# A change to a kernel

A Trainium2 kernel in raw Bass for eight cores. Each change is traced through the code before it is run; then its result is given, and at the end why.

## The inputs

From the reference program:

~~~python
kernel_name = 'mk_seq_postln_d4_jaxref_r8_f7c715'
~~~

The reference program's inputs, by name, type and shape, before any split over the cores:

~~~text
L0_attn_x: float32 [4, 512, 128]
L0_attn_W_in: float32 [128, 512]
L0_attn_b_in: float32 [512]
L0_attn_conv_w: float32 [256, 1, 4]
L0_attn_conv_b: float32 [256]
L0_attn_A: float32 [256, 16]
L0_attn_C: float32 [256, 16]
L0_attn_Dp: float32 [256]
L0_attn_W_out: float32 [256, 128]
L0_attn_b_out: float32 [128]
L0_ffn_router_w: float32 [128, 8]
L0_ffn_router_bias: float32 []
L0_ffn_gate_w: float32 [8, 128, 64]
L0_ffn_up_w: float32 [8, 128, 64]
L0_ffn_down_w: float32 [8, 64, 128]
L0_ffn_s_gate_w: float32 [128, 256]
L0_ffn_s_up_w: float32 [128, 256]
L0_ffn_s_down_w: float32 [256, 128]
L1_attn_w_in: float32 [128, 128]
L1_attn_w_out: float32 [128, 128]
L1_attn_w_gate: float32 [128, 128]
L1_attn_b_gate: float32 [128]
L1_attn_log_decay: float32 [64]
L1_attn_frequency: float32 [64]
L1_attn_coupling: float32 [4, 16, 16]
L1_attn_w_mlp1: float32 [512, 128]
L1_attn_b_mlp1: float32 [512]
L1_attn_w_mlp2: float32 [128, 512]
L1_attn_b_mlp2: float32 [128]
L1_attn_ln1_g: float32 [128]
L1_attn_ln1_b: float32 [128]
L1_attn_ln2_g: float32 [128]
L1_attn_ln2_b: float32 [128]
L1_ffn_W_fc: float32 [512, 128]
L1_ffn_ln_w: float32 [512]
L1_ffn_ln_b: float32 [512]
L1_ffn_W_proj: float32 [128, 512]
L2_attn_wq: float32 [1024, 128]
L2_attn_bq: float32 [1024]
L2_attn_wk: float32 [1024, 128]
L2_attn_bk: float32 [1024]
L2_attn_wv: float32 [1024, 128]
L2_attn_bv: float32 [1024]
L2_attn_wo: float32 [128, 1024]
L2_attn_bo: float32 [128]
L2_ffn_W1: float32 [128, 512]
L2_ffn_b1: float32 [512]
L2_ffn_W2: float32 [512, 128]
L2_ffn_b2: float32 [128]
L3_attn_Wq: float32 [128, 128]
L3_attn_bq: float32 [128]
L3_attn_Wk: float32 [128, 128]
L3_attn_bk: float32 [128]
L3_attn_Wv: float32 [128, 128]
L3_attn_bv: float32 [128]
L3_attn_Wo: float32 [128, 128]
L3_attn_bo: float32 [128]
L3_attn_Wfc: float32 [128, 128]
L3_attn_bfc: float32 [128]
L3_attn_proj: float32 [16, 8]
L3_ffn_Wqkv: float32 [6, 128, 3072]
L3_ffn_q_scale: float32 [6, 64]
L3_ffn_k_scale: float32 [6, 64]
L3_ffn_Wo: float32 [6, 1024, 128]
L3_ffn_ln_g: float32 [6, 128]
L3_ffn_ln_b: float32 [6, 128]
L3_ffn_W1: float32 [6, 128, 682]
L3_ffn_b1: float32 [6, 682]
L3_ffn_W2: float32 [6, 341, 128]
L3_ffn_b2: float32 [6, 128]
~~~

## The kernel

This version passes the check below. Parts that the changes do not touch are left out, as marked.

~~~python
from contextlib import ExitStack, contextmanager
from functools import partial
import numpy as np
import concourse.bass as bass
from concourse import mybir
F32 = mybir.dt.float32
BF16 = mybir.dt.bfloat16
I32 = mybir.dt.int32
ALU = mybir.AluOpType
ACT = mybir.ActivationFunctionType
AX_X = mybir.AxisListType.X
ds = bass.ds
P = 128
CORES, BATCHES = 8, 4
SHARED = CORES // BATCHES
B, L, D = 1, 512, 128
# ... lines 17 to 42 stand in the diff
        self.r = sb("norm_sum", [P, NT, D])
        self.stats = sb("norm_stats", [P, NT, 6])
        self.moments = sb("norm_moments", [P, NT, 2])
        self.veps = sb("norm_veps", [P, NT])
        self.rstd = sb("norm_rstd", [P, NT])
WARM_START, WARM_MIX, WARM_CHECK, WARM_EXPERTS, WARM_NORM, WARM_GATE, WARM_LAYERS = 9, 2, 4, 16, 8, 18, 12
# ... lines 49 to 57 left out
def pool_rstd(e, s, nb, half, eps=LN_EPS, round_=0):
    for i, (first, end) in enumerate(ROOTS):
        tiles, n = slice(first, end), len(ROOTS) * round_ + i + 1
        e.wait_ge(s["moments_ready"], NT * round_ + end)
        e.tensor_scalar(nb.veps[:, tiles], nb.moments[:, tiles, 1], eps, None, ALU.add).then_inc(s["eps_added"], 1)
        e.wait_ge(s["eps_added"], n)
        e.tensor_tensor(nb.rstd[:, tiles], nb.veps[:, tiles], half.to_broadcast([P, end - first]), ALU.pow).then_inc(s["rstd_ready"], 1)
def vector_normalize(e, s, nb, value, out, round_=0, signal=None):
    for i, (first, end) in enumerate(ROOTS):
        e.wait_ge(s["rstd_ready"], len(ROOTS) * round_ + i + 1)
        for t in range(first, end):
# ... lines 69 to 71 left out
E0 = 256
NS = 16
TAPS = 4
SCAN_STEPS = 8
NEWTON_STEPS = 7
CHECKED = NEWTON_STEPS - 2
NEWTON_TOLERANCE = 4e-6
ROWS = 32
PARTS0 = P // ROWS
STEPS0 = L // PARTS0
EC = E0 // P
def recurrence_stage(nc, ps, x_dram, xT_dram, x_all, W, C, CE, half, nb, next_xT, zeros, eg, ternary, ident_bf, mask_bf):
    with ExitStack() as ctx:
        sbl = lambda n, shape, dtype=F32: ctx.enter_context(nc.sbuf_tensor(n, shape, dtype))
        xT = sbl("r_xT", [P, TAPS - 1 + L])
        mixed = sbl("r_mixed", [P, EC, TAPS, ROWS])
        mix = sbl("r_mix", [P, TAPS * ROWS])
        tap_bias = sbl("r_tap_bias", [P, EC, TAPS])
        bias = sbl("r_bias", [P, EC, TAPS - 1 + STEPS0])
        taps = sbl("r_taps", [P, EC, TAPS])
        skip_bias = sbl("r_skip_bias", [P, EC])
        diagonal = sbl("r_diagonal", [P, EC, TAPS, P])
        down = sbl("r_down", [P, P])
        u_first = sbl("r_u_first", [P, 1])
        xp = sbl("r_xp", [P, EC, TAPS - 1 + L])
        sig = sbl("r_sig", [P, EC, L])
        y = sbl("r_y", [P, EC, L])
        xb = sbl("r_x_biased", [P, NT, D])
        h = sbl("r_h", [P, 1 + STEPS0])
        arg, fun, square, slope, residual, step, spare = (
            sbl(f"r_newton_{n}", [P, STEPS0]) for n in ("arg", "fun", "square", "slope", "residual", "step", "spare"))
        norm2, small = sbl("r_newton_norm2", [P, 1]), sbl("r_newton_small", [P, 1])
# ... lines 104 to 126 stand in the diff
                e.wait_ge(s["w_rest"], 16)
                e.wait_ge(s["early_loaded"], 16)
            @block.tensor
# ... lines 130 to 142 stand in the diff
                    if k == 0:
                        e.wait_ge(s["down_ready"], 1)
                        e.wait_ge(s["h_ready"], 1)
                    else:
                        e.wait_ge(s["step_ready"], k)
                    end = h[:, STEPS0:] if k == 0 else step[:, STEPS0 - 1:]
                    e.matmul(starts, down[:], end, start=(k == 0), stop=True, skip_group_check=True).then_inc(s["start_ready"], 1)
                e.wait_ge(s["zeros_ready"], 1)
                keep_warm(e, zeros, ps[7], WARM_START)
                e.wait_ge(s["w_loaded"], 16)
                e.wait_ge(s["mixed_ready"], 1)
                for c in range(EC):
                    mm = e.matmul(ps[6][:, 0:TAPS * ROWS], W["L0_W_in_turned"][:, c * P:(c + 1) * P],
                                  mixed[:, c].rearrange("p k n -> p (k n)"), start=(c == 0), stop=(c == EC - 1))
                mm.then_inc(s["mix_psum"], 1)
                keep_warm(e, zeros, ps[7], WARM_MIX)
                e.wait_ge(s["x_pad_zero"], 1)
                e.wait_ge(s["xT_loaded"], 16)
                e.wait_ge(s["mix_ready"], 1)
                for j in range(PARTS0):
                    for k in range(TAPS):
                        e.matmul(u[ROWS * j:ROWS * (j + 1)], mix[:, ROWS * k:ROWS * (k + 1)], xT[:, STEPS0 * j + k:STEPS0 * (j + 1) + k],
                                 start=(k == 0), stop=False, skip_group_check=True)
                e.wait_ge(s["bias_ready"], 1)
                for j in range(PARTS0):
                    first = 0 if j == 0 else TAPS - 1
                    for c in range(EC):
                        mm = e.matmul(u[ROWS * j:ROWS * (j + 1)], W["L0_A"][:, ROWS * c:ROWS * (c + 1)], bias[:, c, first:first + STEPS0],
# ... lines 171 to 191 stand in the diff
                    for j in range(PARTS0):
                        mm = e.matmul(y_psum(c, j), W["L0_CT"][ROWS * j:ROWS * (j + 1), c * P:(c + 1) * P], h[ROWS * j:ROWS * (j + 1), 1:],
                                      start=False, stop=True, skip_group_check=True)
                        if c == EC - 1:
                            mm.then_inc(s["ch_psum"], 1)
                for t in range(NT):
                    e.wait_ge(s["y_ready"], EC * (t + 1))
                    for c in range(EC):
                        mm = e.matmul(out[t], y[:, c, t * P:(t + 1) * P], W["L0_W_out"][:, c * P:(c + 1) * P], start=(c == 0),
                                      stop=(c == EC - 1))
# ... lines 202 to 207 left out
            def _(e):
                e.memset(zeros[:], 0.0).then_inc(s["zeros_ready"], 1)
                e.memset(xT[:, 0:TAPS - 1], 0.0).then_inc(s["x_pad_zero"], 1)
                e.memset(xp[:, :, 0:TAPS - 1], 0.0).then_inc(s["xp_pad_zero"], 1)
                e.memset(h[:, 0:1], 0.0).then_inc(s["h_zero"], 1)
                e.wait_ge(s["w_loaded"], 16)
                all_taps = [P, EC, TAPS, ROWS]
# ... lines 215 to 223 stand in the diff
                e.tensor_copy(u_first[:], u[:, 0:1]).then_inc(s["u_copied"], 1)
                e.wait_ge(s["u_copied"], 1)
                for k in range(NEWTON_STEPS):
                    e.wait_ge(s["start_ready"], k + 1)
                    e.tensor_tensor(arg[:, 0:1], u_first[:], starts, ALU.add).then_inc(s["arg_ready"], 1)
                    if k:
# ... lines 230 to 247 stand in the diff
                e.wait_ge(s["step_ready"], NEWTON_STEPS)
                e.tensor_tensor(h[:, 1:], h[:, 1:], step[:], ALU.add).then_inc(s["h_ready"], 1)
                e.wait_ge(s["skip_bias_ready"], 1)
                e.wait_ge(s["sig_ready"], EC)
                for j in range(PARTS0):
                    e.wait_ge(s["ch_psum"], j + 1)
                    for c in range(EC):
                        part = slice(STEPS0 * j, STEPS0 * (j + 1))
# ... lines 256 to 261 left out
            def _(e):
                def biased(c):
                    e.wait_ge(s["xp_psum"], c + 1)
                    e.activation(xp[:, c, TAPS - 1:], ps[3 + c][:], ACT.Identity, bias=W["L0_b_in"][:, c:c + 1]).then_inc(s["xp_ready"], 1)
                def opened(c):
                    e.wait_ge(s["z_psum"], c + 1)
                    e.activation(sig[:, c], ps[6 + c][:], ACT.Sigmoid, bias=W["L0_b_in"][:, EC + c:EC + c + 1]).then_inc(s["sig_ready"], 1)
                e.preload_act_table_set("sigmoid_and_others")
                e.wait_ge(s["w_loaded"], 16)
                e.activation(powers.mag[:], W["L1_log_decay"], ACT.Sigmoid).then_inc(s["mag_ready"], 1)
                e.preload_act_table_set("trig_and_small")
                e.wait_ge(s["mix_psum"], 1)
                e.activation(mix[:], ps[6][:, 0:TAPS * ROWS], ACT.Copy).then_inc(s["mix_ready"], 1)
                scalar_sines(e, s, powers)
                e.wait_ge(s["h_zero"], 1)
# ... lines 277 to 282 stand in the diff
                    e.activation(square[:], fun[:], ACT.Square).then_inc(s["square_ready"], 1)
                    if k < EC:
                        biased(k)
                    elif k < 2 * EC:
                        opened(k - EC)
# ... lines 288 to 295 stand in the diff
                    e.wait_ge(s["h_ready"], NEWTON_STEPS + 1)
                    for j in range(PARTS0):
                        if j:
                            e.dma_start(h[ROWS:, 0:1], h[0:P - ROWS, STEPS0:]).then_inc(s["part_moved"], 16)
                            e.wait_ge(s["part_moved"], 16 * j)
                        with e.Fori(0, STEPS0 // SCAN_STEPS) as i:
# ... lines 302 to 307 left out
                            e.sem_clear(s["h_step"])
                e.sem_inc(s["scan_done"], 1)
                e.wait_ge(s["w_rest"], 16)
                for i in range(2):
                    if i:
                        e.wait_ge(s["parts_ready"], i)
# ... lines 314 to 319 stand in the diff
                then = counted(e, s["bias_step"])
                e.memset(down[:, 0:ROWS], 0.0).then_inc(s["down_zero"], 1)
                e.wait_ge(s["w_loaded"], 16)
                by_tap = lambda name: W[name].rearrange("p (c k) -> p c k", k=TAPS)
                per_tap = lambda column: column.unsqueeze(2).to_broadcast([P, EC, TAPS])
                then(e.tensor_tensor(tap_bias[:], by_tap("L0_conv_w"), per_tap(W["L0_b_in"][:, 0:EC]), ALU.mult))
                then(e.tensor_tensor(bias[:, :, 0], W["L0_conv_b"], tap_bias[:, :, TAPS - 1], ALU.add))
                for k in range(1, TAPS):
                    then(e.tensor_tensor(bias[:, :, k], bias[:, :, k - 1], tap_bias[:, :, TAPS - 1 - k], ALU.add))
                e.tensor_copy(bias[:, :, TAPS:], bias[:, :, TAPS - 1:TAPS].to_broadcast([P, EC, STEPS0 - 1])).then_inc(s["bias_ready"], 1)
                e.wait_ge(s["c_loaded"], 16)
                e.wait_ge(s["down_zero"], 1)
                e.tensor_copy(down[:, ROWS:], C["ident"][:, 0:P - ROWS]).then_inc(s["down_ready"], 1)
                e.tensor_tensor(taps[:], by_tap("L0_conv_w"), per_tap(W["L0_Dp"]), ALU.mult).then_inc(s["taps_ready"], 1)
                e.tensor_tensor(skip_bias[:], W["L0_conv_b"], W["L0_Dp"], ALU.mult).then_inc(s["skip_bias_ready"], 1)
                e.wait_ge(s["taps_ready"], 1)
                square_taps = [P, TAPS, P]
                for c in range(EC):
                    e.tensor_tensor(diagonal[:, c], C["ident"].unsqueeze(1).to_broadcast(square_taps),
# ... lines 339 to 344 stand in the diff
                e.tensor_copy(mask_bf[:], CE["causal_mask"]).then_inc(s["masks_ready"], 1)
                pool_rstd(e, s, nb, half)
KS = 64
CH = 64
NCH = L // CH
# ... lines 350 to 353 left out
POWER_SIGNALS = " phase_step mag_ready rest_ready sines_ready hold_ready power_step joined_psum joined_ready"
class Eigen:
    def __init__(self, sb):
        self.cos = sb("eig_cos", [P, CH])
        self.sin = sb("eig_sin", [P, CH])
        self.minus_sin = sb("eig_minus_sin", [P, CH])
        self.decay = sb("eig_decay", [P, NCH, CH])
        self.joined = sb("eig_joined", [P, D])
class PowerBuffers:
    def __init__(self, sb):
        self.phase, self.turns, self.rest, self.half, self.sq, self.sin, self.hold = (
            sb(f"pow_{k}", [P, CH]) for k in ("phase", "turns", "rest", "half", "sq", "sin", "hold"))
        self.mag = sb("pow_mag", [P, 1])
def counted(e, semaphore):
    n = [0]
    def then(i):
        n[0] += 1
# ... lines 371 to 379 stand in the diff
    then(e.scalar_tensor_tensor(b.rest[:], b.turns[:], -TWO_PI_2, b.rest[:], ALU.mult, ALU.add))
    then(e.scalar_tensor_tensor(b.rest[:], b.turns[:], -TWO_PI_3, b.rest[:], ALU.mult, ALU.add))
    e.tensor_scalar(b.rest[:], b.rest[:], 3.1415925, -3.1415925, ALU.min, ALU.max).then_inc(s["rest_ready"], 1)
def scalar_sines(e, s, b):
    e.wait_ge(s["rest_ready"], 1)
# ... lines 385 to 396 stand in the diff
    if step == 1:
# ... lines 398 to 404 stand in the diff
def tensor_join(e, s, W, joined):
    e.matmul(joined, W["L1_coupling"], W["L1_w_out"], start=True, stop=True).then_inc(s["joined_psum"], 1)
def scalar_joined(e, s, eg, joined):
    e.wait_ge(s["joined_psum"], 1)
    e.activation(eg.joined[:], joined, ACT.Copy).then_inc(s["joined_ready"], 1)
# ... lines 410 to 413 left out
class TernaryBuffers:
    def __init__(self, sb):
        self.part, self.total, self.gamma, self.rgamma = (sb(f"ter_{k}", [P, 2]) for k in ("part", "total", "gamma", "rgamma"))
        self.absolute, self.above, self.below = (sb(f"ter_{k}", [P, HID3]) for k in ("absolute", "above", "below"))
# ... lines 418 to 422 left out
def scalar_total(e, s, b, total):
    e.wait_ge(s["total_psum"], 1)
    e.activation(b.total[:], total, ACT.Copy).then_inc(s["total_ready"], 1)
# ... lines 426 to 430 left out
def pool_ternary(e, s, W, b):
    then = counted(e, s["ternary_step"])
    for i, name in enumerate(TERNARY):
        w = W[name]
        then(e.tensor_scalar(b.above[:], w, b.rgamma[:, i:i + 1], 0.5, ALU.mult, ALU.is_gt))
# ... lines 436 to 439 left out
def tensor_turn(e, src, bank, ident, signal, ready=None, before=0):
# ... lines 441 to 443 left out
        mm = e.transpose(bank[:, t * P:(t + 1) * P], src(t), ident)
# ... lines 445 to 447 left out
def keep_warm(e, zeros, bank, products):
    for _ in range(products):
        e.matmul(bank[:], zeros[:, 0:P], zeros[:], start=True, stop=True)
# ... lines 451 to 455 left out
        mm = e.transpose(banks[t // (NT - 1)][:, t * P:(t + 1) * P], x_all[:, t], ident)
# ... lines 457 to 463 left out
def vector_finish(e, s, nb, y, x, x_all, relu=False, round_=0, signal=None):
    for step in range(NT + 2):
        if step < NT:
            e.wait_ge(s["out_psum"], step + 1)
# ... lines 468 to 481 left out
NE, TOPK = 8, 4
# ... lines 483 to 487 left out
def experts_stage(nc, ps, x_all, W, C, half, nb, xT, zeros, ternary, W_later, ident_bf):
    with ExitStack() as ctx:
# ... lines 490 to 512 left out
        with stage(nc, "moe", names) as (block, s):
# ... lines 514 to 518 left out
            def _(e):
                e.dma_start(W_later.all[:], W_later.dram).then_inc(s["later_loaded"], 16)
                e.wait_ge(s["later_loaded"], 16)
            @block.tensor
            def _(e):
# ... lines 524 to 559 left out
                    spread(n)
                    down(n - 2)
                down(CHUNKS - 2)
                down(CHUNKS - 1)
# ... lines 564 to 570 stand in the diff
                e.wait_ge(s["gate_psum"], 1)
                for c in range(CHUNKS):
                    if c >= 2:
                        e.wait_ge(s["up_read"], c - 1)
# ... lines 575 to 577 left out
            def _(e):
# ... lines 579 to 602 left out
                first = bc(C["comes_first"].rearrange("p (i j) -> p i j", j=NE).unsqueeze(1), s4)
# ... lines 604 to 636 left out
def eigen_stage(nc, ps, x_all, W, C, half, nb, xT, zeros, eg):
    with ExitStack() as ctx:
# ... lines 639 to 641 left out
        gate = sbl("eig_gate", [P, NT, D])
# ... lines 643 to 652 left out
        with stage(nc, "eig", names) as (block, s):
# ... lines 654 to 691 left out
            def _(e):
                e.preload_act_table_set("sigmoid_and_others")
                for r in range(2):
# ... lines 695 to 697 left out
                    if r == 0:
                        e.wait_ge(s["gate_psum"], 1)
                        e.activation(gate[:].rearrange("p t d -> p (t d)"), ps[3][:], ACT.Sigmoid).then_inc(s["gate_ready"], 1)
# ... lines 701 to 706 left out
            def _(e):
# ... lines 708 to 711 left out
                e.tensor_tensor(z[:], chunked(ps[1][:]), bc(eg.cos[:]), ALU.mult).then_inc(s["turned_in"], 1)
                e.wait_ge(s["beta_psum"], 2)
                e.tensor_tensor(z2[:], chunked(ps[2][:]), bc(eg.minus_sin[:]), ALU.mult).then_inc(s["turned_in"], 1)
# ... lines 715 to 721 left out
                e.tensor_tensor(z[:], dd[:], bc(eg.cos[:]), ALU.mult).then_inc(s["c_half"], 1)
                e.wait_ge(s["c_half"], 1)
                first = z[:, 1:, 0]
                e.tensor_tensor(first, chunked(ps[1][:])[:, 0:NCH - 1, CH - 1], first, ALU.add).then_inc(s["c_ready"], 1)
                e.wait_ge(s["swap2_psum"], 1)
                e.tensor_tensor(z2[:], chunked(ps[6][:]), bc(eg.sin[:]), ALU.mult).then_inc(s["c_ready"], 1)
# ... lines 728 to 732 left out
                e.tensor_tensor(x1[:], gate[:], x_all[:], ALU.add).then_inc(s["x1_ready"], 1)
# ... lines 734 to 828 left out
def causal_stage(nc, ps, x_all, W, C, half, nb, xT, zeros, banks, ident_bf, mask_bf, prefetch):
# ... lines 830 to 835 left out
    for engine in ("scalar", "vector", "gpsimd"):
# ... lines 837 to 847 left out
    with ExitStack() as ctx:
# ... lines 849 to 859 left out
        with stage(nc, "att", names) as (block, s):
# ... lines 861 to 922 left out
            def _(e):
                for quad in range(QUADS4):
# ... lines 925 to 933 left out
                    if quad == 0:
                        for to, dram in prefetch:
                            e.dma_start(to, dram).then_inc(s["prefetched"], 16)
# ... lines 937 to 940 left out
            def _(e):
# ... lines 942 to 975 left out
                def values(w):
                    quad, qt = divmod(w, NT)
                    steps = steps_of_values(w)
# ... lines 979 to 996 left out
                def project(t, pairs):
                    for c in pairs:
                        e.wait_ge(s["o_read"], 2 * (c // 2) + t // 2 + 1)
                        mm = e.matmul(Y(t), oT[:, c, t * P:(t + 1) * P], W["L2_wo"][:, c * P:(c + 1) * P], start=(c == 0),
                                      stop=(c == PAIRS4 - 1), skip_group_check=True)
                    if c == PAIRS4 - 1:
                        mm.then_inc(s["out_psum"], 1)
# ... lines 1004 to 1018 left out
            def _(e):
                def exponentials(u):
                    p, i = divmod(u, 2)
                    e.wait_ge(s["bias_ready"], p + 1)
# ... lines 1023 to 1029 left out
                for what, n in work_of4("scalar"):
                    if what == "rope":
                        if n == 0:
                            for which in range(2):
                                for odd in range(2):
                                    e.wait_ge(s[f"added_{'qk'[which]}"], odd + 1)
                                    for j in by_act(0, which, odd):
                                        e.activation(head_half(0, which, odd, j), rotated_half(which, odd, j), ACT.Copy).then_inc(s["rope_copied"], 1)
# ... lines 1038 to 1041 left out
            def _(e):
# ... lines 1043 to 1061 left out
                def maxima(p):
# ... lines 1063 to 1068 left out
                    e.tensor_scalar(nmx[:, places(p)], mx[:, places(p)], -SCALE4, None, ALU.mult).then_inc(s["bias_ready"], 1)
# ... lines 1070 to 1100 left out
def relu_stage(nc, ps, x_all, W, C, half, nb, xT, zeros):
    HC = HID5 // P
    with ExitStack() as ctx:
# ... lines 1104 to 1107 left out
        with stage(nc, "mlp", names) as (block, s):
            @block.tensor
            def _(e):
# ... lines 1111 to 1113 left out
                for c, t in contraction_order(HC):
                    if t == 0:
                        e.wait_ge(s["h_ready"], c + 1)
# ... lines 1117 to 1122 left out
            def _(e):
                for c in range(HC):
                    e.wait_ge(s["h_psum"], c + 1)
                    e.activation(hT[:, c], ps[1 + c][:], ACT.Relu, bias=W["L2f_b1"][:, c:c + 1]).then_inc(s["h_ready"], 1)
# ... lines 1127 to 1140 left out
def features_stage(nc, ps, x_all, W, C, half, nb, xT, zeros, second, x_win, x_in):
    HF = FEATS // P
    with ExitStack() as ctx:
# ... lines 1144 to 1162 left out
        with stage(nc, "rf", names) as (block, s):
# ... lines 1164 to 1232 left out
            def _(e):
# ... lines 1234 to 1237 left out
                e.activation(v1[:, :, 0:D], ps[3][:].rearrange("p (t d) -> p t d", d=D), ACT.Copy).then_inc(s["v_ready"], 1)
# ... lines 1239 to 1243 left out
                for m in range(HF):
                    e.wait_ge(s["fT_psum"], m + 1)
                    e.activation(fT[:, m], ps[4 + m][:], ACT.Copy).then_inc(s["fT_ready"], 1)
                e.wait_ge(s["oT_psum"], 1)
                e.activation(oT[:], ps[0][:], ACT.Copy).then_inc(s["oT_ready"], 1)
# ... lines 1249 to 1329 left out
WIN = 32
# ... lines 1331 to 1353 left out
class LayerBuffers:
    def __init__(self, nc, ctx, first_weights):
        sbl = lambda n, shape, dtype=F32: ctx.enter_context(nc.sbuf_tensor(n, shape, dtype))
        self.weights = [first_weights] + [sbl(f"lay_weights{i}", [P, LAYER_WIDTH]) for i in range(1, WEIGHT_BUFFERS)]
        self.at, o = {}, 0
        for n, w in LAYER_COLUMNS:
            self.at[n] = slice(o, o + w)
            o += w
        self.ident = sbl("lay_ident", [P, P], BF16)
        self.zeros = sbl("lay_zeros", [P, WARM_COLUMNS], BF16)
        self.mask = sbl("lay_mask", [P, 2, GP * KEYS7], BF16)
        self.table = sbl("lay_table", [P, 2, 4, WT, DK7])
        self.xT = sbl("lay_xT", [P, 1 + LW])
        self.raw = sbl("lay_raw", [P, RAW_BUFFERS, 2 * INNER7])
        self.sq = sbl("lay_sq", [P, 2 * INNER7])
        self.part = sbl("lay_turned", [P, 2 * INNER7])
        self.qk = sbl("lay_qk", [P, 2 * INNER7])
        self.v = sbl("lay_v", [P, 2, INNER7])
        self.blocks = sbl("lay_v_blocks", [P, BLOCK_BUFFERS, WINDOWS, PAIRS7 * DK7])
        self.oT = sbl("lay_oT", [P, 2, PAIRS7, P])
        self.qT = sbl("lay_qT", [P, PAIRS7, 2, P])
        self.kT = sbl("lay_kT", [P, PAIRS7, WIN + LW])
        self.ss = sbl("lay_squares", [P, QK_BUFFERS, 2 * H7])
        self.norm2 = sbl("lay_norm2", [P, QK_BUFFERS, 2 * H7])
        self.ln = sbl("lay_log", [P, 2 * H7])
        self.seed = sbl("lay_seed", [P, 2 * H7])
        self.step = sbl("lay_step", [P, 2, 2 * H7])
        self.rn = sbl("lay_rnorm", [P, QK_BUFFERS, 2 * H7])
        self.mx = sbl("lay_max", [P, 4, 2, GP])
        self.sm = sbl("lay_sum", [P, 4, GP, 2])
        self.rs = sbl("lay_rsum", [P, 4, GP, 2])
        self.scores = sbl("lay_scores", [P, 2, GP, 2, KEYS7])
        self.prob = sbl("lay_prob", [P, 2, GP, 2, KEYS7])
        self.probT = sbl("lay_probT", [P, 2, GP, P])
        self.o = sbl("lay_o", [P, 2, GP, 2, DK7])
        self.xg = sbl("lay_x_mlp", [P, 2, D])
        self.xgb = sbl("lay_x_mlp_biased", [P, 2, D])
        self.xs = sbl("lay_x_shifted", [P, D])
        self.xgT = sbl("lay_x_mlpT", [P, P])
        self.hid = sbl("lay_hidden", [P, HC7, P])
        self.stats = sbl("lay_stats", [P, 6])
        self.moments = sbl("lay_moments", [P, 2])
        self.veps = sbl("lay_veps", [P, 1])
        self.rstd = sbl("lay_rstd", [P, 1])
# ... lines 1398 to 1419 left out
def work_of(engine):
    for n in range(-2, TILES + 3):
        for item in ORDER[engine]:
# ... lines 1423 to 1426 left out
            else:
                what, d = item.split()
                if 0 <= n + int(d) < TILES:
                    half = what[-1] if what[-1] in "01" else ""
                    yield what.removesuffix(half), int(half or 0), n + int(d)
def layers_stage(nc, ps, banks, x_win, x_in, C, late, half, lb, layers_dram, nb, out):
# ... lines 1433 to 1448 left out
    W = lambda n, name: lb.w(layer_of(n), name)
    loads_of = lambda layer: (layer + layer % 2) // 2
    OWN, NEXT = 16 * (2 * WINDOWS - 1) * 2, 16 * 2
    with stage(nc, "lay", names) as (block, s):
        S = lambda u, odd: ps[2 + 2 * (u % 2) + odd]
# ... lines 1454 to 1518 left out
        def turned(e, what, n):
# ... lines 1520 to 1525 left out
            for hf in range(2):
                to, of = slice(32 * hf, 32 * hf + 32), slice(32 - 32 * hf, 64 - 32 * hf)
                sin = lb.table[:, layer_of(n) % 2, 1 if what == "q" else 3, at(n), to].unsqueeze(1).to_broadcast([P, H7, DK7 // 2])
                e.tensor_tensor(part[:, :, to], src[:, :, of], sin, ALU.mult).then_inc(s[f"turned_ready_{what}"], 1)
# ... lines 1530 to 1563 left out
        def _(e):
# ... lines 1565 to 1571 left out
            def fill(slot):
# ... lines 1573 to 1576 left out
                if what == "x":
                    if n >= WT:
                        wait_read(e, ("mlp", 0, n - WT))
# ... lines 1580 to 1630 left out
            def scores(u):
# ... lines 1632 to 1643 left out
                for j in range(GP):
                    for w in range(WINDOWS):
                        queries = slice(WIN * w, WIN * (w + 1))
                        first = at(n) * P + WIN * w
# ... lines 1648 to 1685 left out
        def _(e):
            def take(slot):
# ... lines 1688 to 1692 left out
                elif what == "x":
                    e.activation(lb.xT[0:HALF, at(n) * P:(at(n) + 1) * P], src[0:HALF, 0:P], ACT.Copy).then_inc(s["first_half_turned"], 1)
                    e.activation(lb.xT[HALF:, 1 + at(n) * P:1 + (at(n) + 1) * P], src[HALF:, 0:P], ACT.Copy).then_inc(read_signal(slot), 1)
                elif what in ("q", "k"):
# ... lines 1697 to 1702 left out
                    e.activation(lb.raw[:, n % RAW_BUFFERS, o:o + 512], src[:], ACT.Copy).then_inc(read_signal(slot), 1)
                elif what == "mlpT":
                    e.activation(lb.xgT[:], src[:, 0:P], ACT.Identity, bias=W(n, "ln")[:, 1:2], scale=W(n, "ln")[:, 0:1]).then_inc(read_signal(slot), 1)
            def gelu(n):
# ... lines 1707 to 1709 left out
                if n >= 1:
                    wait_full(e, ("mlp", 0, n - 1))
# ... lines 1712 to 1722 left out
            def seed(n):
                e.wait_ge(s["norm2_ready_k"], n + 1)
                e.wait_ge(s["norm2_ready_q"], n + 1)
                e.activation(lb.ln[:], lb.norm2[:, n % QK_BUFFERS], ACT.Ln).then_inc(s["log_ready"], 1)
# ... lines 1727 to 1730 left out
            def load(layer, early):
                cols = slice(0, EARLY_WIDTH) if early else slice(EARLY_WIDTH, LAYER_WIDTH)
                e.dma_start(lb.weights[layer % 2][:, cols], layers_dram[layer][:, cols]).then_inc(s[f"{'early' if early else 'later'}{layer % 2}"], 16)
            def weights(n):
                layer = layer_of(n)
                if layer >= 1 and layer + 1 < DEPTH:
                    wait_read(e, ("mlp", 0, n - WT))
# ... lines 1738 to 1761 left out
        def _(e):
# ... lines 1763 to 1768 left out
            def newton(n):
                k = n % QK_BUFFERS
                e.wait_ge(s["seed_ready"], n + 1)
                e.scalar_tensor_tensor(lb.step[:, 0], lb.seed[:], -0.5, lb.norm2[:, k], ALU.mult, ALU.mult).then_inc(s["step0_ready"], 1)
                e.wait_ge(s["step0_ready"], n + 1)
                e.tensor_tensor(lb.step[:, 1], lb.step[:, 0], lb.seed[:], ALU.mult).then_inc(s["step1_ready"], 1)
                e.wait_ge(s["step1_ready"], n + 1)
                e.scalar_tensor_tensor(lb.rn[:, k], lb.step[:, 1], 1.5, lb.seed[:], ALU.add, ALU.mult).then_inc(s["rnorm_ready"], 1)
# ... lines 1777 to 1788 left out
            def take(slot):
# ... lines 1790 to 1802 left out
                elif what == "value":
                    wait_read(e, ("gate", 0, n))
# ... lines 1805 to 1868 left out
        def _(e):
# ... lines 1870 to 1875 left out
            def rstd(n):
# ... lines 1877 to 1879 left out
                e.tensor_tensor(lb.rstd[:], lb.veps[:], half, ALU.pow).then_inc(s["rstd_ready"], 1)
            def bias(n):
                e.wait_ge(s["xg_ready"], n + 1)
                if n >= 2:
                    wait_read(e, ("mlp", 0, n - 2))
# ... lines 1885 to 1894 left out
            for t in range(WT):
# ... lines 1896 to 1898 left out
                e.tensor_tensor(nb.rstd[:, t:t + 1], nb.veps[:, t:t + 1], half, ALU.pow).then_inc(s["whole_rstd"], 1)
class Packed:
    def __init__(self, nc, ctx, name, layout, dram, first=()):
        self.width = sum(w for _, w in layout)
        self.all = ctx.enter_context(nc.sbuf_tensor(name + "_sb", [P, self.width], F32))
        self.dram = dram
        self.at = {}
        self.ends = []
        o = 0
        for n, w in layout:
            self.at[n] = (o, w)
            o += w
            if n in first:
                self.ends.append(o)
    def __getitem__(self, name):
        o, w = self.at[name]
        return self.all[:, o:o + w]
class Names:
    def __init__(self, *packs):
        self.packs = packs
    def __getitem__(self, name):
        return next(p for p in self.packs if name in p.at)[name]
def build(nc, a, layouts):
    with ExitStack() as ctx:
        def sb(name, shape, dtype=F32):
            return ctx.enter_context(nc.sbuf_tensor(name, shape, dtype))
        banks = ctx.enter_context(nc.psum_tensor("banks", [P, BANKS, BANK], F32))
        ps = [banks[:, i] for i in range(BANKS)]
        x_all = sb("x_all", [P, B * NT, D])
        C = Packed(nc, ctx, "constants", layouts["constants"], a["constants"])
        nb = NormBuffers(sb)
        half = C["minus_half"]
        xT = sb("x_batchT", [P, L])
        second = sb("second_window", [P, 1], mybir.dt.int32)
        x_win, x_in = sb("x_window", [P, WT, D]), sb("x_in", [P, WT, D])
        late = Packed(nc, ctx, "late", layouts["late"], a["late"])
        first_weights = sb("lay_weights0", [P, LAYER_WIDTH])
        with ExitStack() as early:
            sbe = lambda n, shape, dtype=F32: early.enter_context(nc.sbuf_tensor(n, shape, dtype))
            W_later = Packed(nc, early, "weights_later", layouts["weights_later"], a["weights_later"])
            CE = Packed(nc, early, "early", layouts["early"], a["early"])
            CC = Names(C, CE)
            zeros = sbe("zeros", [P, BANK], BF16)
# ... lines 1942 to 1948 stand in the diff
                experts_stage(*args, ternary, W_later, ident_bf)
                eigen_stage(*args, eg)
                ternary_stage(*args)
            args = (nc, ps, x_all, W_later, CC, half, nb, xT, zeros)
            prefetch = [(late.all[:], late.dram), (first_weights[:], a["layers"][0]), (second[:], a["second"])]
# ... lines 1954 to 1956 left out
        layers_stage(nc, ps, banks, x_win, x_in, C, late, half, LayerBuffers(nc, ctx, first_weights), a["layers"], nb, a["out"])
def host_layouts(v, window):
    def rows(w):
        w = np.asarray(w)
        k, m = w.shape
        return w.reshape(k // P, P, m).transpose(1, 0, 2).reshape(P, -1)
    def cols(b):
        return np.asarray(b).reshape(-1, P).T
    def row(b):
        b = np.asarray(b).reshape(1, -1)
        return np.repeat(b, P, 0)
    z = np.zeros
    weights = []
    add = lambda n, w: weights.append((n, np.ascontiguousarray(w, dtype=np.float32)))
    A = np.asarray(v["L0_attn_A"])
    A_pad = z((E0, ROWS), np.float32)
    A_pad[:, :NS] = A
    CT = z((PARTS0, ROWS, E0), np.float32)
    CT[:, :NS] = np.asarray(v["L0_attn_C"]).T
    add("L0_W_in_turned", rows(np.asarray(v["L0_attn_W_in"])[:, :E0].T))
    add("L0_b_in", cols(v["L0_attn_b_in"]))
    cw = np.asarray(v["L0_attn_conv_w"]).reshape(E0 // P, P, TAPS).transpose(1, 0, 2).reshape(P, -1)
    add("L0_conv_w", cw)
    add("L0_conv_b", cols(v["L0_attn_conv_b"]))
    add("L0_A", rows(A_pad))
# ... lines 1982 to 1987 stand in the diff
    add("L0_W_out", rows(v["L0_attn_W_out"]))
    add("L0_b_out", row(v["L0_attn_b_out"]))
    add("moe_router", np.asarray(v["L0_ffn_router_w"]))
    pairs = lambda w: np.asarray(w).transpose(1, 0, 2).reshape(D, NE * IE)
# ... lines 1992 to 1994 left out
    add("moe_down", rows(np.concatenate([np.asarray(v["L0_ffn_down_w"]).reshape(NE * IE, D), np.asarray(v["L0_ffn_s_down_w"])], 0)))
# ... lines 1996 to 2000 left out
    add("L1_w_in_swapped", np.concatenate([w_in[KS:], w_in[:KS]]).T)
# ... lines 2002 to 2015 left out
    first_weights, weights = weights, []
# ... lines 2017 to 2023 left out
    two_pairs = np.asarray(v["L2_attn_wo"]).T.reshape(QUADS4, 2, 2, DK4, D)
    add("L2_wo", rows(two_pairs.transpose(0, 2, 1, 3, 4).reshape(H4 * DK4, D)))
# ... lines 2026 to 2039 left out
    add("L3_proj", proj)
    constants = []
    addc = lambda n, w: constants.append((n, np.ascontiguousarray(w, dtype=np.float32)))
# ... lines 2043 to 2051 stand in the diff
    for part in range(PARTS):
        for i in range(NE):
            spread[part * NE + i, IE * i:IE * (i + 1)] = 1
    adde("pair_of_expert", spread)
    adde("comes_first", np.repeat((np.arange(NE)[None] < np.arange(NE)[:, None]).reshape(1, -1), P, 0))
    adde("swap", np.roll(np.eye(P), KS, 0))
    f32 = np.float32
    i, j = np.arange(P)[:, None], np.arange(P)[None]
    adde("causal_mask", np.where(j > i, MASKED, 0.0))
    theta = f32(10000.0) ** (np.arange(0, DK4, 2, dtype=f32) / f32(DK4))
    freqs = np.arange(L, dtype=f32)[:, None] * (f32(1) / theta)[None]
    emb = np.concatenate([freqs, freqs], 1).T
    sign = np.where(np.arange(DK4) % 2 == 0, -1.0, 1.0)[:, None]
    for odd, name in enumerate(("even", "odd")):
        adde(f"rope4_cos_{name}", np.tile(np.cos(emb)[odd::2], (4, 1)))
        adde(f"rope4_sin_{name}", np.tile((np.sin(emb) * sign)[odd::2], (4, 1)))
    adde("head_of_feature", np.arange(P)[:, None] // DH6 == np.arange(H6)[None])
    own = np.zeros((P, FEATS // P, D + H6))
    for m in range(FEATS // P):
        h = (m * P + np.arange(P)) // M6
        own[:, m, :D] = h[:, None] == np.arange(D)[None] // DH6
        own[:, m, D:] = h[:, None] == np.arange(H6)[None]
    adde("own_columns", own.reshape(P, -1))
    late = []
    addl = lambda n, w: late.append((n, np.ascontiguousarray(w, dtype=np.float32)))
    back = np.arange(P)[:, None] % WIN - (np.arange(KEYS7)[None] - WIN)
    band = np.where((back >= 0) & (back <= WIN), 0.0, MASKED)
    first = np.where((np.arange(P)[:, None] < WIN) & (np.arange(KEYS7)[None] < WIN), MASKED, band)
    addl("band_masks", np.concatenate([np.tile(first, (1, GP)), np.tile(band, (1, GP))], 1))
# ... lines 2081 to 2116 left out
def kernel(**v):
# ... lines 2118 to 2121 left out
    lay = laid[0][1]
    x = np.asarray(v["L0_attn_x"])
    in_maps = []
    for core in range(CORES):
# ... lines 2126 to 2133 left out
    for batch in range(BATCHES):
        first, second = (results[SHARED * batch + part]["out"] for part in range(SHARED))
# ... lines 2136 to 2138 left out
~~~

## The check

Each version is built for the chip and then run in the instruction-level simulator with its race detector on. The run must end, and the outputs must be finite and agree with the reference within bounds. A version can fail by a data race, a semaphore race, a deadlock, NaN or inf, wrong values, a read of memory that it has not written, or a refusal by the build. The simulator fills memory that was never written with NaN and refuses most reads of bytes that still belong to an earlier tile.

## Change 1, to the kernel above

~~~diff
--- before.py
+++ after.py
@@ -17,26 +17,34 @@
 NT = L // P
 LN_EPS = 1e-5
 BANKS, BANK = 8, 512
-FIRST_SEMAPHORE = 110
+FIRST_SEMAPHORES, END_SEMAPHORES = (110, 182), 256
 MASKED = -1e30
 LARGEST = 3e38
 class Signals:
-    def __init__(self, nc, ctx, stage, names):
+    def __init__(self, nc, ctx, stage, names, first, end):
         self.nums = []
         self.of = {}
         for i, n in enumerate(names.split()):
-            s = ctx.enter_context(nc.semaphore(f"{stage}_{n}", num=FIRST_SEMAPHORE + i))
+            assert first + i < end
+            s = ctx.enter_context(nc.semaphore(f"{stage}_{n}", num=first + i))
             self.nums.append(s.num)
             self.of[n] = s
     def __getitem__(self, name):
         return self.of[name]
+STAGES = ("rec", "moe", "eig", "tern", "att", "mlp", "rf", "lay")
 @contextmanager
 def stage(nc, name, signals):
+    turn = STAGES.index(name) % 2
+    first, end = FIRST_SEMAPHORES[turn], (*FIRST_SEMAPHORES, END_SEMAPHORES)[turn + 1]
     with ExitStack() as ctx:
-        s = Signals(nc, ctx, name, signals)
+        s = Signals(nc, ctx, name, signals, first, end)
         with nc.Block(no_gpsimd_drain=True) as block:
             yield block, s
-        nc.all_engine_barrier(sems_to_clear=range(min(s.nums), max(s.nums) + 1))
+        used = range(min(s.nums), max(s.nums) + 1)
+        if name == STAGES[-1]:
+            nc.all_engine_barrier(sems_to_clear=used)
+        else:
+            nc.gpsimd.sem_clear(used)
 NORM_SIGNALS = " sum_ready stats_ready moments_ready eps_added rstd_ready"
 class NormBuffers:
     def __init__(self, sb):
@@ -104,23 +112,24 @@
         rows_small = sbl("r_newton_rows_small", [1, 1], I32)
         powers = PowerBuffers(sbl)
         u = ps[5][:, 0:STEPS0]
-        starts, rows_small_psum = ps[0][:, 0:1], ps[0][0:1, 256:257]
+        starts, rows_small_psum = ps[0][:, 0:1], ps[7][0:1, 0:1]
         out = [ps[i][:, 0:P] for i in (6, 7, 0, 5)]
         joined, total = ps[3][:, 256:256 + D], ps[4][:, 256:258]
         y_psum = lambda c, j: ps[1 + j][:, STEPS0 * c:STEPS0 * (c + 1)]
-        end_second = W.ends[1]
+        end_first, end_projection, end_second = W.ends
         names = ("zeros_ready x_pad_zero xp_pad_zero h_zero x_loaded xT_loaded w_loaded w_second w_rest early_loaded c_loaded "
-                 "mixed_ready mix_psum mix_ready bias_step bias_ready taps_ready diagonal_ready down_zero down_ready u_ready u_copied "
+                 "w_projection mixed_ready mix_psum mix_ready bias_step bias_ready taps_ready diagonal_ready down_zero down_ready u_ready u_copied "
                  "xp_psum xp_ready z_psum sig_ready start_ready h_ready arg_ready fun_ready square_ready slope_ready residual_ready "
                  "step_ready norm2_ready small_ready rows_small_psum rows_small_ready scan_done h_step part_moved ch_psum skip_bias_ready "
                  "xb_ready y_ready out_psum masks_ready" + POWER_SIGNALS + TERNARY_SIGNALS + NORM_SIGNALS + NEXT_SIGNALS)
         with stage(nc, "rec", names) as (block, s):
             @block.sync
             def _(e):
-                e.dma_start(W.all[:, 0:W.ends[0]], W.dram[:, 0:W.ends[0]]).then_inc(s["w_loaded"], 16)
+                e.dma_start(W.all[:, 0:end_first], W.dram[:, 0:end_first]).then_inc(s["w_loaded"], 16)
                 e.dma_start(xT[:, TAPS - 1:], xT_dram).then_inc(s["xT_loaded"], 16)
                 e.dma_start(C.all[:], C.dram).then_inc(s["c_loaded"], 16)
-                e.dma_start(W.all[:, W.ends[0]:end_second], W.dram[:, W.ends[0]:end_second]).then_inc(s["w_second"], 16)
+                e.dma_start(W.all[:, end_first:end_projection], W.dram[:, end_first:end_projection]).then_inc(s["w_projection"], 16)
+                e.dma_start(W.all[:, end_projection:end_second], W.dram[:, end_projection:end_second]).then_inc(s["w_second"], 16)
                 e.dma_start(x_all[:], x_dram.rearrange("(j p) d -> p j d", p=P)).then_inc(s["x_loaded"], 16)
                 e.dma_start(W.all[:, end_second:], W.dram[:, end_second:]).then_inc(s["w_rest"], 16)
                 e.dma_start(CE.all[:], CE.dram).then_inc(s["early_loaded"], 16)
@@ -130,13 +139,18 @@
             def _(e):
                 def project(c):
                     e.matmul(ps[3 + c][:], W["L0_W_in"][:, c * P:(c + 1) * P], xT[:, TAPS - 1:], start=True, stop=True).then_inc(s["xp_psum"], 1)
-                def gate(c):
-                    e.matmul(ps[6 + c][:], W["L0_W_in"][:, E0 + c * P:E0 + (c + 1) * P], xT[:, TAPS - 1:], start=True,
-                             stop=True).then_inc(s["z_psum"], 1)
-                def convolve(c, j):
-                    e.wait_ge(s["xp_ready"], EC)
-                    e.wait_ge(s["diagonal_ready"], c + 1)
-                    for k in range(TAPS):
+                def gate(c, i):
+                    half = slice(L // 2 * i, L // 2 * (i + 1))
+                    mm = e.matmul(ps[6 + c][:, half], W["L0_W_in"][:, E0 + c * P:E0 + (c + 1) * P], xT[:, TAPS - 1:][:, half],
+                                  start=True, stop=True)
+                    if i == 1:
+                        mm.then_inc(s["z_psum"], 1)
+                def convolve(first, end):
+                    for n in range(first, end):
+                        c, j, k = n // (PARTS0 * TAPS), n // TAPS % PARTS0, n % TAPS
+                        if j == 0 and k == 0:
+                            e.wait_ge(s["xp_ready"], c + 1)
+                            e.wait_ge(s["diagonal_ready"], c + 1)
                         e.matmul(y_psum(c, j), diagonal[:, c, k], xp[:, c, STEPS0 * j + k:STEPS0 * (j + 1) + k],
                                  start=(k == 0 and c == 0), stop=False, skip_group_check=True)
                 def bring_down(k):
@@ -171,21 +185,29 @@
                                       start=False, stop=(c == EC - 1), skip_group_check=True)
                 mm.then_inc(s["u_ready"], 1)
                 bring_down(0)
-                e.wait_ge(s["w_second"], 16)
-                for c in range(EC):
-                    project(c)
+                e.wait_ge(s["w_projection"], 16)
+                project(0)
+                project(1)
                 bring_down(1)
-                for c in range(EC):
-                    gate(c)
+                gate(0, 0)
+                gate(0, 1)
+                gate(1, 0)
                 bring_down(2)
+                gate(1, 1)
                 e.wait_ge(s["xp_pad_zero"], 1)
-                for i in range(2 * EC):
-                    for j in range(PARTS0 // 2):
-                        convolve(i // 2, PARTS0 // 2 * (i % 2) + j)
-                    bring_down(3 + i)
+                convolve(0, 5)
+                bring_down(3)
+                convolve(5, 12)
+                bring_down(4)
+                convolve(12, 19)
+                bring_down(5)
+                convolve(19, 26)
+                bring_down(6)
                 e.wait_ge(s["small_ready"], 1)
                 e.matmul(rows_small_psum, small[:], C["ones"][:, 0:1], start=True, stop=True).then_inc(s["rows_small_psum"], 1)
-                keep_warm(e, zeros, ps[7], WARM_CHECK)
+                convolve(26, 32)
+                keep_warm(e, zeros, ps[6], WARM_CHECK)
+                e.wait_ge(s["w_second"], 16)
                 e.wait_ge(s["h_ready"], NEWTON_STEPS + 1)
                 e.wait_ge(s["scan_done"], 1)
                 for c in range(EC):
@@ -215,9 +237,8 @@
                 e.tensor_tensor(mixed[:], W["L0_A"].rearrange("p (c n) -> p c n", n=ROWS).unsqueeze(2).to_broadcast(all_taps),
                                 W["L0_conv_w"].rearrange("p (c k) -> p c k", k=TAPS).unsqueeze(3).to_broadcast(all_taps),
                                 ALU.mult).then_inc(s["mixed_ready"], 1)
-                e.wait_ge(s["c_loaded"], 16)
-                vector_phases(e, s, W, C, powers)
-                vector_decay(e, s, C, powers, eg)
+                vector_phases(e, s, W, powers)
+                vector_decay(e, s, W, powers, eg)
                 e.wait_ge(s["u_ready"], 1)
                 e.wait_ge(s["h_ready"], 1)
                 e.tensor_tensor(arg[:, 1:], u[:, 1:], h[:, 1:STEPS0], ALU.add).then_inc(s["arg_ready"], 1)
@@ -230,18 +251,18 @@
                         e.wait_ge(s["step_ready"], k)
                         e.tensor_tensor(h[:, 1:], h[:, 1:], step[:], ALU.add).then_inc(s["h_ready"], 1)
                     if k < 4:
-                        vector_power(e, s, C, powers, eg, k)
+                        vector_power(e, s, W, powers, eg, k)
                     e.wait_ge(s["fun_ready"], k + 1)
                     e.wait_ge(s["h_ready"], k + 1)
                     e.tensor_tensor(residual[:], fun[:], h[:, 1:], ALU.subtract).then_inc(s["residual_ready"], 1)
-                    if k == CHECKED + 1:
-                        e.wait_ge(s["norm2_ready"], 1)
-                        e.tensor_scalar(small[:], norm2[:], 1.0, None, ALU.is_le).then_inc(s["small_ready"], 1)
                     e.wait_ge(s["square_ready"], k + 1)
                     e.tensor_scalar(slope[:], square[:], -1.0, 1.0, ALU.mult, ALU.add).then_inc(s["slope_ready"], 1)
                     e.wait_ge(s["residual_ready"], k + 1)
                     e.wait_ge(s["slope_ready"], k + 1)
                     e.tensor_tensor_scan(step[:], slope[:], residual[:], 0.0, ALU.mult, ALU.add).then_inc(s["step_ready"], 1)
+                    if k == CHECKED:
+                        e.wait_ge(s["norm2_ready"], 1)
+                        e.tensor_scalar(small[:], norm2[:], 1.0, None, ALU.is_le).then_inc(s["small_ready"], 1)
                     if k < NEWTON_STEPS - 1:
                         e.wait_ge(s["step_ready"], k + 1)
                         e.tensor_tensor(arg[:, 1:], arg[:, 1:], step[:, 0:STEPS0 - 1], ALU.add).then_inc(s["arg_ready"], 1)
@@ -277,6 +298,9 @@
                 e.wait_ge(s["u_ready"], 1)
                 e.activation(h[:, 1:], u, ACT.Tanh).then_inc(s["h_ready"], 1)
                 for k in range(NEWTON_STEPS):
+                    if k == CHECKED + 1:
+                        e.wait_ge(s["rows_small_psum"], 1)
+                        e.activation(rows_small[:], rows_small_psum, ACT.Copy).then_inc(s["rows_small_ready"], 1)
                     e.wait_ge(s["arg_ready"], 2 * (k + 1))
                     e.activation(fun[:], arg[:], ACT.Tanh).then_inc(s["fun_ready"], 1)
                     e.wait_ge(s["fun_ready"], k + 1)
@@ -288,8 +312,6 @@
                     elif k == CHECKED:
                         e.wait_ge(s["residual_ready"], CHECKED + 1)
                         e.activation(spare[:], residual[:], ACT.Square, scale=1.0 / NEWTON_TOLERANCE, accum_out=norm2[:]).then_inc(s["norm2_ready"], 1)
-                e.wait_ge(s["rows_small_psum"], 1)
-                e.activation(rows_small[:], rows_small_psum, ACT.Copy).then_inc(s["rows_small_ready"], 1)
                 e.wait_ge(s["rows_small_ready"], 1)
                 converged = e.value_load(rows_small[0:1, 0:1], min_val=0, max_val=P)
                 with e.If(converged != P):
@@ -314,6 +336,7 @@
                     scalar_absolute(e, s, W, ternary, i)
                 scalar_joined(e, s, eg, joined)
                 scalar_total(e, s, ternary, total)
+                e.preload_act_table_set("exp_and_others")
                 scalar_copy_next(e, s, next_xT, (ps[1], ps[2]))
             @block.gpsimd
             def _(e):
@@ -339,6 +362,7 @@
                                     taps[:, c].unsqueeze(2).to_broadcast(square_taps), ALU.mult).then_inc(s["diagonal_ready"], 1)
                 e.wait_ge(s["w_second"], 16)
                 e.wait_ge(s["x_loaded"], 16)
+                e.wait_ge(s["h_ready"], NEWTON_STEPS + 1)
                 e.tensor_tensor(xb[:], x_all[:], W["L0_b_out"].unsqueeze(1).to_broadcast([P, NT, D]), ALU.add).then_inc(s["xb_ready"], 1)
                 e.wait_ge(s["early_loaded"], 16)
                 e.tensor_copy(ident_bf[:], C["ident"]).then_inc(s["masks_ready"], 1)
@@ -371,9 +395,9 @@
         i.then_inc(semaphore, 1)
         e.wait_ge(semaphore, n[0])
     return then
-def vector_phases(e, s, W, C, b):
+def vector_phases(e, s, W, b):
     then = counted(e, s["phase_step"])
-    then(e.tensor_scalar(b.phase[:], C["steps"], W["L1_frequency"], None, ALU.mult))
+    then(e.tensor_scalar(b.phase[:], W["powers_steps"], W["L1_frequency"], None, ALU.mult))
     then(e.tensor_scalar(b.turns[:], b.phase[:], 1 / (2 * np.pi), ROUND, ALU.mult, ALU.add))
     then(e.tensor_scalar(b.turns[:], b.turns[:], -ROUND, None, ALU.add))
     then(e.scalar_tensor_tensor(b.rest[:], b.turns[:], -TWO_PI_1, b.phase[:], ALU.mult, ALU.add))
@@ -385,12 +409,12 @@
     e.activation(b.sin[:], b.rest[:], ACT.Sin).then_inc(s["sines_ready"], 1)
     e.activation(b.half[:], b.rest[:], ACT.Sin, scale=0.5).then_inc(s["sines_ready"], 1)
     e.preload_act_table_set("sigmoid_and_others")
-def vector_decay(e, s, C, b, eg):
+def vector_decay(e, s, W, b, eg):
     e.wait_ge(s["mag_ready"], 1)
-    e.tensor_scalar(b.hold[:], C["not_first"], b.mag[:], None, ALU.mult).then_inc(s["hold_ready"], 1)
+    e.tensor_scalar(b.hold[:], W["powers_not_first"], b.mag[:], None, ALU.mult).then_inc(s["hold_ready"], 1)
     e.wait_ge(s["hold_ready"], 1)
     e.tensor_copy(eg.decay[:], b.hold[:].unsqueeze(1).to_broadcast([P, NCH, CH]))
-def vector_power(e, s, C, b, eg, step):
+def vector_power(e, s, W, b, eg, step):
     if step == 0:
         e.wait_ge(s["sines_ready"], 2)
         e.tensor_tensor(b.sq[:], b.half[:], b.half[:], ALU.mult).then_inc(s["power_step"], 1)
@@ -398,7 +422,7 @@
         e.wait_ge(s["power_step"], 1)
         e.tensor_scalar(eg.cos[:], b.sq[:], -2.0, 1.0, ALU.mult, ALU.add)
     if step == 2:
-        e.tensor_scalar(eg.sin[:], b.sin[:], C["half_sign"], None, ALU.mult).then_inc(s["power_step"], 1)
+        e.tensor_scalar(eg.sin[:], b.sin[:], W["powers_half_sign"], None, ALU.mult).then_inc(s["power_step"], 1)
     if step == 3:
         e.wait_ge(s["power_step"], 2)
         e.tensor_scalar(eg.minus_sin[:], eg.sin[:], -1.0, None, ALU.mult)
@@ -564,7 +588,6 @@
                 keep_warm(e, zeros, ps[5], WARM_EXPERTS)
             @block.scalar
             def _(e):
-                e.preload_act_table_set("exp_and_others")
                 e.wait_ge(s["shifted"], 1)
                 e.activation(ex[:], lg[:], ACT.Exp).then_inc(s["exp_ready"], 1)
                 e.preload_act_table_set("silu_and_others")
@@ -1942,7 +1965,7 @@
             ident_bf, mask_bf = sbe("ident_bf", [P, P], BF16), sbe("mask_bf", [P, P], BF16)
             with ExitStack() as first:
                 sbf = lambda n, shape, dtype=F32: first.enter_context(nc.sbuf_tensor(n, shape, dtype))
-                W = Packed(nc, first, "weights", layouts["weights"], a["weights"], first=("L1_frequency", "L0_b_out"))
+                W = Packed(nc, first, "weights", layouts["weights"], a["weights"], first=("L1_frequency", "L0_W_in", "L0_b_out"))
                 eg, ternary = Eigen(sbf), TernaryBuffers(sbf)
                 recurrence_stage(nc, ps, a["L0_attn_x"], a["L0_attn_xT"], x_all, W, C, CE, half, nb, xT, zeros, eg, ternary, ident_bf, mask_bf)
                 args = (nc, ps, x_all, W, CC, half, nb, xT, zeros)
@@ -1982,6 +2005,9 @@
     add("L0_Dp", cols(v["L0_attn_Dp"]))
     twice = lambda c: np.concatenate([np.asarray(c)] * 2).reshape(P, 1)
     add("L1_log_decay", twice(v["L1_attn_log_decay"]))
+    add("powers_steps", np.repeat(np.arange(CH).reshape(1, -1), P, 0))
+    add("powers_not_first", np.repeat((np.arange(CH) > 0).reshape(1, -1), P, 0))
+    add("powers_half_sign", np.where(np.arange(P) < KS, 1.0, -1.0).reshape(P, 1))
     add("L1_frequency", twice(v["L1_attn_frequency"]))
     add("L0_W_in", np.asarray(v["L0_attn_W_in"]))
     add("L0_CT", CT.reshape(P, E0))
@@ -2043,9 +2069,6 @@
     addc("ident", np.eye(P))
     addc("ones", np.ones((P, P)))
     addc("minus_half", np.full((P, 1), -0.5))
-    addc("steps", np.repeat(np.arange(CH).reshape(1, -1), P, 0))
-    addc("not_first", np.repeat((np.arange(CH) > 0).reshape(1, -1), P, 0))
-    addc("half_sign", np.where(np.arange(P) < KS, 1.0, -1.0).reshape(P, 1))
     early = []
     adde = lambda n, w: early.append((n, np.ascontiguousarray(w, dtype=np.float32)))
     spread = np.zeros((P, PAIRS * P))
~~~

### Trace

1. Hunks in order.
- Stage wrapper: semaphores start at 110 or 182 by turn; the closing `all_engine_barrier` stays only for "lay", the others get `nc.gpsimd.sem_clear(used)`.
- Recurrence setup: `rows_small_psum` goes from bank 0 to `ps[7][0:1, 0:1]`; `W.ends` has three entries; `w_projection` is added with its own DMA.
- Tensor helpers: `gate(c, i)` by halves; `convolve(first, end)` over n = 0..31, waiting `xp_ready` c + 1.
- Tensor body: new interleaving; `keep_warm` into `ps[6]`; the `w_second` wait moves late.
- Vector: `c_loaded` wait removed; `small` moves from trip 6 to trip 5.
- Scalar: `rows_small` copy moves into trip 6; exp table preload moves to the end of "rec" and leaves "moe".
- Pool: added wait `h_ready` 8.
- Power helpers and host: `steps`, `not_first`, `half_sign` move from C to W under `powers_` names.

2. Semaphore numbers. Execution order is rec, moe, eig, tern, att, mlp, rf, lay, so the turns alternate 0, 1, 0, 1. Even stages own 110..181 (72 numbers), odd ones 182..255 (74). For "rec", the printed names count 11 + 12 + 11 + 10 + 4 = 48, plus 8 power and 5 norm signals, 61 in all. `TERNARY_SIGNALS` and `NEXT_SIGNALS` are left out, leaving 11 places for them. The exact total, and those of the other stages, cannot be formed from the printed lines. The largest number, 255, lies inside the 256 hardware semaphores the Trainium skill gives in its quick reference.

3. Can a clear meet a wait? In the passing code the clear came with a barrier after `nc.Block(...)`. Now Pool clears a finished stage's range right after the Block closes, and the next stage uses the disjoint range. For the stage after next, Pool must have passed its clear in order to finish the intervening stage's Block. This rests on the Block's exit joining the engines, which is builder behaviour not printed; the old order, Block then clearing barrier, is consistent with it. Given that join, rec's clear of 110.. is ordered after every rec wait and before eig's first increment. The last stage keeps its clearing barrier. Nothing printed contradicts this.

4. DMAs. The layout order is `powers_*`, `L1_frequency`, `L0_W_in`, `L0_CT`, `L0_W_out`, `L0_b_out`, so the ends come in that order and the four slices tile W. `project` reads `L0_W_in` after `wait_ge(s["w_projection"], 16)`; `gate` follows on the same queue. `L0_CT` and `L0_W_out` are read after the late `w_second` wait, and Pool waits `w_second` before `L0_b_out`. Each DMA has its own semaphore, so 16 means landed.

5. Removed `c_loaded` wait on Vector. The helpers now read `W["powers_steps"]`, `W["powers_not_first"]`, `W["powers_half_sign"]`, all ahead of `L1_frequency`, hence within `0:end_first`; Vector waits `w_loaded` 16 before `mixed`. Shapes are [P,64], [P,64], [P,1]. The tensor reads of `down` and `C["ones"]` come after `down_ready`, which Pool signals after `c_loaded`. No printed Vector line reads C without that order.

6. Does `convolve` overwrite bank 4 before `biased(1)` has read it? `y_psum(c, j)` is `ps[1 + j]`, while `project(1)` fills `ps[4]`. At n = 0 only `xp_ready` 1 is awaited. Trips: n = 0..3 write bank 1; n = 4 starts bank 2; n = 8..11 write bank 3, safe because `xp_ready` 1 means `biased(0)` finished; n = 12..15 write bank 4 with `xp_ready` 2 not yet awaited. But `convolve(12, 19)` stands after `bring_down(4)`, which waits `step_ready` 4. Step 4 is Vector trip 3, behind `square_ready` 4. Scalar issues that square in trip 3, after `biased(1)` in trip 1, and the Trainium skill's PSUM page calls the ScalarE queue strict FIFO. So bank 4's reader is done. This order is indirect but real.

7. The other convolution facts: n = 16 waits `xp_ready` 2 and `diagonal_ready` 2 before c = 1 is read. `start` is true only at n = 0, 4, 8, 12, once per bank; c = 1 lands on columns 128..255, whose bits are clear, so its first tap overwrites and the rest add. The last call, `convolve(26, 32)`, finishes (1,2) and (1,3) before the CT products. The pieces 0-5, 5-12, 12-19, 19-26, 26-32 cover 32 products once. The `xp` pad is set on Vector before `h_zero`, which Scalar awaits before it produces `xp_ready`.

8. Gate halves. Both have `start=True`; the second clears bits over the bank, but by the PSUM page only bits, not data, and nothing adds to the first half afterwards. The increment comes on half 1, so `z_psum` reaches 2 in total. `opened(0)` in trip 2 needs `gate(0, 1)`, which stands after `bring_down(1)` (step 1). `opened(1)` in trip 3 needs `gate(1, 1)`, after `bring_down(2)` (step 2). Both earlier steps are available, so no cycle.

9. Bank 7 and the check. `opened(1)` reads bank 7 in trip 3. The check product follows `small_ready`, set after `norm2_ready` from Scalar trip 5, later in the same FIFO. Bank 7 is then left alone: `convolve(26, 32)` uses banks 3 and 4, `keep_warm` uses bank 6, whose reader `opened(0)` is also earlier. The next writer of bank 7 is `out[1]`, after `scan_done`, which Scalar signals past its wait on `rows_small_ready`. The reader is thus alone in the bank.

10. Does moving the check make a cycle? Vector trip 5: residual, slope, scan (`step_ready` 6), then wait `norm2_ready`. Scalar trip 5 needs `arg_ready` 12, then `residual_ready` 6, both earlier. Tensor: `bring_down(6)` on step 6 gives `start_ready` 7, before the wait on `small_ready`. Scalar trip 6 waits `rows_small_psum`, which needs only `small`. Vector trip 6 waits `start_ready` 7, already issued, then `fun_ready` 7. Every wait points backwards. `norm2` is read after its accumulation's signal, and `residual` is rewritten in trip 6 only after Scalar read it.

11. Pool's wait: `h_ready` gets 1 from Scalar, 6 from Vector trips 1..6 and 1 at the end, 8 = `NEWTON_STEPS + 1`. The diagonals and `bias` precede it on Pool, and nothing Vector or Tensor needs for Newton follows it. No cycle there.

12. Exp table. After the preload only `scalar_copy_next` remains in "rec"; its body is left out. If it copies, as named, the skill's ScalarE page puts copy in every set. "moe" opens with Exp on the set already active; the `silu` load follows as before.

13. Weighing. No printed line yields a fault. The riskiest new access is the bank 4 write at n = 12 without `xp_ready` 2, closed by `bring_down(4)`'s `e.wait_ge(s["step_ready"], k)`. What stays open is the Block's exit join and the unseen signal counts against 72 and 74. The forecast is a pass.

Verdict before the run: it passes the check (chance of passing: 82 in 100).

### Result

The version passed the check. It also gave the right result on a Trainium2 chip.

## Why change 1 passed

A near version failed with a data race:

~~~text
PsumBankConflict: PSUM bank conflict (core 0): DVE READ(banks) and the earlier PE WRITE(banks) both use PSUM bank 0, partitions 0-31, and nothing orders them: the earlier instruction is PE instruction #77 and engine DVE is only synchronized with PE instructions through #76.
Prior Instruction I-162 :  PE Matmult wait:S[rec_small_ready]>=1 out=[dt.float32@banks_set+256:[[4096, 1], [1, 1]]] in=[dt.float32@constants_sb_set+128:[[257, 128], [1, 1]], dt.float32@r_newton_small_set:[[1, 128], [1, 1]]] start_tensor_calc=True stop_tensor_calc=True tile_size=(128, 32) tile_position=(0, 0)  update:S[rec_rows_small_psum]++1
[cut]
~~~

From that version to this one:

~~~diff
--- before.py
+++ after.py
@@ -113,5 +113,5 @@
         powers = PowerBuffers(sbl)
         u = ps[5][:, 0:STEPS0]
-        starts, rows_small_psum = ps[0][:, 0:1], ps[0][0:1, 256:257]
+        starts, rows_small_psum = ps[0][:, 0:1], ps[7][0:1, 0:1]
         out = [ps[i][:, 0:P] for i in (6, 7, 0, 5)]
         joined, total = ps[3][:, 256:256 + D], ps[4][:, 256:258]
@@ -207,5 +207,5 @@
                 e.matmul(rows_small_psum, small[:], C["ones"][:, 0:1], start=True, stop=True).then_inc(s["rows_small_psum"], 1)
                 convolve(26, 32)
-                keep_warm(e, zeros, ps[7], WARM_CHECK)
+                keep_warm(e, zeros, ps[6], WARM_CHECK)
                 e.wait_ge(s["w_second"], 16)
                 e.wait_ge(s["h_ready"], NEWTON_STEPS + 1)
~~~

The place most easily broken is the check product's bank. `small_ready` is now incremented in Newton trip 5 (`if k == CHECKED`), so Tensor may issue `e.matmul(rows_small_psum, ...)` right after `bring_down(6)`. Vector's trip 6 then still has to run `e.tensor_tensor(arg[:, 0:1], u_first[:], starts, ALU.add)`, a read of `ps[0]` ordered only by `start_ready` 7.

The near version kept the product at `ps[0][0:1, 256:257]`. Its message names that Matmult (wait on `rec_small_ready`, output `banks_set+256`) as PE #77, with DVE synchronized only through #76. Counted over the printed Tensor code, the check product is the 77th product and `bring_down(6)` the 76th. `bring_down(6)` raises `start_ready` to 7, and the Vector read of bank 0 that waits for that count is the `starts` read of trip 6. Different columns do not help: the PSUM page and the message both count by bank and 32-partition quadrant.

Before this change `small` was computed in trip 6, behind Vector's last `starts` read, so `small_ready` protected the shared bank.

Here `ps[7][0:1, 0:1]` keeps the two apart. Bank 7's earlier reader, `opened(1)`, runs in Scalar trip 3, ahead of `norm2_ready` in trip 5. Moving `keep_warm` to `ps[6]` leaves the result standing until Scalar copies it; the next writer, `out[1]`, follows `scan_done`, which Scalar raises after waiting for `rows_small_ready`.

The trace in hindsight. Step 9 decided it: it takes bank 7's reader, writers and next user in order and finds the copy alone there. It does not say what the old bank would have met, Vector's trip 6 read of `starts`, and step 13 ranks the bank 4 write at n = 12 as riskier. That write is closed as step 6 says, by `step_ready` 4.

Steps 2, 3 and 12 rest in part on what is not printed: the unseen signal counts, the Block's exit join, and the body of `scalar_copy_next`. The simulator pass settles these for this program there; the chip run gave the right result but does not establish the ordering in general.

To carry over. When a signal that releases a PSUM write is moved earlier, list every other engine's access to that bank that used to come before the signal, whatever its columns, and check that each is still ordered or that the write has moved to another bank or 32-partition quadrant.
